# A change to a kernel

A Trainium2 kernel in raw Bass. Each change is traced through the code before it is run; then its result is given, and at the end why.

## The inputs

The reference program's inputs, by name, type and shape:

~~~text
x: float32 [6250, 256]
src: int32 [106250]
dst: int32 [106250]
L0_gnn_W_layer: float32 [256, 256]
L0_gnn_b_layer: float32 [256]
L0_gnn_w_a1: float32 [1, 256]
L0_gnn_b_a1: float32 [1]
L0_gnn_w_a2: float32 [1, 256]
L0_gnn_b_a2: float32 [1]
L0_mix_W_qkv: float32 [256, 768]
L0_mix_b_qkv: float32 [768]
L0_mix_W_out: float32 [256, 256]
L0_mix_b_out: float32 [256]
L0_ffn_router_w: float32 [8, 256]
L0_ffn_w1: float32 [8, 682, 256]
L0_ffn_w2: float32 [8, 256, 682]
L0_ffn_w3: float32 [8, 682, 256]
~~~

## The kernel

This version passes the check below. Parts that the changes do not touch are left out, as marked.

~~~python
from contextlib import ExitStack
import concourse.bass as bass
from concourse import mybir
ALU = mybir.AluOpType
ACT = mybir.ActivationFunctionType
AX = mybir.AxisListType
F32 = mybir.dt.float32
I32 = mybir.dt.int32
BF16 = mybir.dt.bfloat16
P = 128
N = 6250
C = 256
E = 106250
NT = 49
LAST = N - 48 * P
NB = 7
SW = NB * P
HEAD = 6 * P * P
ROWS6 = (E - HEAD) // P
REST6 = E - HEAD - ROWS6 * P
PAD0 = 64
NBK = 49
LAST_KEY = 63 * 256 + 127
KEY_BASE = 1 << 14
GT = 880
G = 4
NG = GT // G
USED = 878
REST = USED - (NG - 1) * G
RING = 8
XR = 10
TW = C + 2
DUMMY = NT * P
F = 682
FH = F // 2
FC = 6
FL = F - 5 * P
NE = 8
LATE = 2
MT = 105
PAIRS = 2 * NT
LEFT = 40
HOT_RING = 10
SLOPE = 0.01
EPS = 1e-5
def build(nc, x, src, dst, w_h, w_hT, b_h, w_a, b_a, w_qkv, w_vT, b_qkv, w_out, b_out, b_cols, w_router, w13, w2, out):
    assert (E + NBK * 127) // P <= USED <= GT <= SW and 0 < REST <= G and ROWS6 < PAD0 and (2 * N + NE * 127) // P <= MT
    ctx = ExitStack()
    with ctx:
        def sem(name):
            return ctx.enter_context(nc.semaphore(name))
        psum_all = ctx.enter_context(nc.psum_tensor("psum", [P, 8 * 512], F32))
        def dram(name, shape, dt):
            return nc.dram_tensor(name, shape, dt).ap()
        table_d = dram("table", [DUMMY + 1, TW], F32)
        mix_d = dram("mix_inputs", [NT, P, 2 * C], F32)
        q2t_d, xnt_d = mix_d[:, :, 0:C], mix_d[:, :, C:2 * C]
        half_d = xnt_d
        xn_d = dram("normalised", [NT * P + 1, C], F32)
        gate_d = dram("gates", [PAIRS * P + 1, 1], F32)
        ACC_W, W2_W, W13_W = NT * TW, NE * FC * C, NE * 2 * 2 * F
        R1, R2, R3, R4 = 0, ACC_W, ACC_W + W2_W, ACC_W + W2_W + W13_W
        arena = ctx.enter_context(nc.sbuf_tensor("arena", [P, 52900], F32))
        at = {1: R1, 2: R2, 3: R3, 4: R4}
        ends = {1: R3, 2: R3, 3: R4, 4: 52900}
        def take(region, width, dt=F32, parts=P):
            a = at[region]
            at[region] += width
            assert at[region] <= ends[region], (region, dict(at))
            v = arena[0:parts, a:a + width]
            return v if dt == F32 else v.bitcast(dt)
        def restart(region):
            at[region] = {1: R1, 2: R2, 3: R3, 4: R4}[region]
        w13_sb = arena[:, R3:R4]
        ident, ones, before, iota = take(4, P), take(4, P), take(4, P), take(4, P)
        zeros = take(4, 2 * TW)
        iota_i = take(4, P, I32)
        a12 = take(4, 2 * NT)
        shift = take(4, 1)
        valid = take(4, NT)
        small = take(4, 64)
        gate = take(4, PAIRS)
        et_i, row_i = take(4, P, I32), take(4, P, I32)
        router = take(4, 2 * NE)
        ohb, prod = arena[:, R1:R1 + GT], arena[:, R1 + GT:R1 + 2 * GT]
        row_t, col_t = take(1, SW, I32), take(1, SW, I32)
        key_t = take(1, SW, I32)
        same_b, ohb_b = key_t[:, 0:GT // 2].bitcast(BF16), key_t[:, GT // 2:GT].bitcast(BF16)
        row_f = take(1, SW)
        turn_t = [take(1, SW) for _ in range(2)]
        turn_r = [take(1, SW) for _ in range(2)]
        sign_out = [r[:, h * SW // 2:(h + 1) * SW // 2].bitcast(BF16) for r in turn_r for h in range(2)]
        keys = take(1, SW, I32)
        bound = take(1, NBK)
        above = take(1, NBK + 1)
        spread = take(1, P)
        lane_c, lane_ci = take(1, 1), take(1, 1, I32)
        bits_i, bits = take(1, 7, I32), take(1, 7)
        flip = take(1, 8)
        last_sign = take(1, 2)
        pad_seq, pad_key = take(1, P), take(1, P, I32)
        pad_on = take(1, P)
        pad_n, pad_count = take(1, 1, I32), take(1, 1)
        pad_step = take(1, 1)
        hist = take(1, NT)
        scan = take(1, 2 * (64 + NT))
        tiles_i = take(1, NT, I32)
        first = take(1, 2 * NT)
        edge = take(1, 2)
        bweight = take(1, 1, BF16)[:, 0:1]
        at[2] = at[1]
        QK, VO, H0, ONE, A0 = 0, 2 * C, 3 * C, 4 * C, 4 * C + 1
        WW, HW = 4 * C + 3, C + 3
        wcat = take(2, 2 * WW)
        wnat = take(2, 2 * C)
        wa_sb = take(2, 4)
        wvt_sb, wout_sb = take(2, 2 * C), take(2, 2 * C)
        bias = take(2, WW)
        bias_parts = take(2, H0 // 2, BF16)
        ones_b = take(2, P // 2, BF16)
        at_p = at[2]
        psum = [psum_all[:, i * 512:(i + 1) * 512] for i in range(8)]
        s = {}
        again = {}
        for j in range(8):
            again[f"half_in{j}"] = (f"x_in{j}", 80)
        again["router_in"] = ("x_in9", 16 * len(range(9, NT, XR)))
        again["x2_first"], again["x2_out"] = ("q2t_out0", 16 * len(range(0, NT, 3))), ("q2t_out1", 16 * len(range(1, NT, 3)))
        again["w2_in"] = ("weights_in", 16 * 11)
        for new, old_ in (("names_ready", "iota_ready"), ("gates_turned", "consts_ready"), ("gates_lifted", "pool_lanes"),
                          ("counts_added", "folded"), ("experts_turned", "ones_ready"), ("exps_ready", "zeros_ready"),
                          ("exponents_ready", "spread_ready"), ("counts_ready", "hist_sums"), ("tiles_counted", "first_ready"),
                          ("gates_ready", "rows_ready"), ("sources_ready", "edges_cleared"), ("places_ready", "pool_filled")):
            again[new] = (old_, 1)
        again["gates_out"] = ("edges_in", 96)
        for new, old_ in (("hot_by_vector", "a12_ready"), ("steps_ready", "q2_ready"), ("hot_used", "k2_ready")):
            again[new] = (old_, NT)
        again["xn_out"], again["xn_left"] = ("x_in8", 80), ("q2t_out2", 16 * len(range(2, NT, 3)))
        for new, old_ in (("y_done", "h_done"), ("yo_ready", "h_taken"), ("gate_done", "qk_done"),
                          ("xs_turned", "q2_turned"), ("xst_ready", "q2t_ready"), ("up_done", "xn_turned"),
                          ("logits_done", "kn_ready"), ("xn2t_ready", "xnt_ready")):
            again[new] = (old_, NT)
        again["x2_ready"], again["mid_done"] = ("x2_ready", 0), ("mid_done", 0)
        def after(name, value):
            return value + again[name][1]
        def S(name):
            name = again.get(name, (name, 0))[0]
            if name not in s:
                s[name] = sem(name)
            return s[name]
        def due(value):
            return not isinstance(value, int) or value > 0
        class Order:
            def __init__(self, eng, name):
                self.eng, self.name, self.n = eng, name, 0
            def __call__(self, ins):
                self.n += 1
                ins.then_inc(S(self.name), 1)
                return ins
        def phase(eng, k):
            eng.drain().then_inc(S("stage_done"), 1)
            eng.wait_ge(S("stage_done"), 5 * k)
# ... lines 163 to 214 left out
        MS = 2
# ... lines 216 to 219 left out
        MR, LOADS = 46, 8
        EARLY_HALVES = 4
# ... lines 222 to 234 left out
        passed, et_lane = take(4, NE), take(4, 1)
        token_i, token = take(4, PAIRS, I32), take(4, PAIRS)
        spare_i, spare = take(4, 1, I32), take(4, 1)
        from_i, value_i = take(4, P, I32), take(4, P, I32)
        gate_t = take(4, P)
        slot_gate = [take(4, 1) for _ in range(4)]
        restart(1)
        xs = [take(1, C) for _ in range(2)]
        xst = [take(1, C) for _ in range(2)]
        before_experts = at[1]
        top = take(1, PAIRS)
        hit, masked2 = take(1, NT * NE), take(1, NT * NE)
        best = take(1, NT)
        below = take(1, NT * NE + NT)
        chosen, ranks = take(1, NE * PAIRS), take(1, NE * PAIRS)
        pos_f, pos_i = take(1, PAIRS), take(1, PAIRS, I32)
        place_i, place = take(1, 2 * PAIRS, I32), take(1, 2 * PAIRS)
        zsum, den2 = take(1, NT), take(1, NT)
        twice, empty = take(1, MT), take(1, MT)
        lane_hot = [take(1, 2 * P) for _ in range(HOT_RING)]
        tile_step = [take(1, 2 * (MT + 1)) for _ in range(HOT_RING)]
        tile_back, step_sums, doubled = take(1, PAIRS), take(1, MT + 1), take(1, MT)
        assert at[1] <= R1 + LEFT * TW
        at[1] = before_experts
        sig = [take(1, FC * P) for _ in range(2)]
        silu = take(1, FC * P)
        up_end = [take(1, P) for _ in range(2)]
        PW = 11 * P
        picked = [take(1, 2 * PW) for _ in range(2)]
        gg = [take(1, FC * P) for _ in range(2)]
        yo = [take(1, C) for _ in range(2)]
        w2_sb = arena[:, R2:R3]
        def ds(i, n=1):
            return slice(i, i + n) if isinstance(i, int) else bass.ds(i, n)
        def tile_of(t, j):
            return t[j] if isinstance(j, int) else t[bass.ds(j, 1), :, :].rearrange("a p c -> (a p) c")
        block = ctx.enter_context(nc.Block())
        from_here = dict(at)
        rows_ps = cols_ps = psum_all[:, 0:SW]
        sums_ps = psum_all[:, SW:SW + NT + 1]
        qk_ps, h_ps, q2t_ps, xnt_ps = psum[4], psum[5], psum[6][:, C:2 * C], psum[7][:, 0:C]
        edge_ps = psum_all[0:NT, SW + NT + 1:SW + NT + 3]
        gram_ps, ksq_ps = [psum[2][:, 0:C + 1], psum[3][:, 0:C + 1]], psum[3][:, C + 1:C + 3]
        gram_all = psum_all.rearrange("p (b c) -> p b c", c=512)[:, 2:4, :]
        def halves(ap, d, h):
            return ap.rearrange("p (g h d) -> p g h d", h=2, d=d)[:, :, h, :]
        PIECES, BATCH = 5, 5
        SLOTS = PIECES * NT + 7
        LANE, GAP, EARLY, BUCKETS = 18, 3, 2, 16
        def dealt(step):
            return 1 + step % 2
        def phase_slots(steps):
            return GAP + sum(dealt(e) for e in range(steps))
        class Slots:
            def __init__(self, emit):
                self.emit, self.n = emit, 0
            def __call__(self, count):
                for _ in range(min(count, SLOTS - self.n)):
                    self.emit(self.n)
                    self.n += 1
        def tile_at(slot, lag):
            i, r = divmod(slot - lag, PIECES)
            return i if r == 0 and 0 <= i < NT else None
        def batch_at(slot, lag):
            b, r = divmod(slot - lag, PIECES * BATCH)
            return b if r == 0 and 0 < b < -(-NT // BATCH) else None
        def k_steps(tiles):
            return 2 * tiles + max(0, tiles - N // P)
        def first_sync(sp):
            sp.wait_ge(S("edges_cleared"), 1)
            for to, of in ((row_t, src), (col_t, dst)):
                sp.dma_start(to[:, 0:HEAD // P], of[0:HEAD].rearrange("(p t) -> p t", p=P)).then_inc(S("edges_in"), 16)
                sp.dma_start(to[0:ROWS6, HEAD // P:SW], of[HEAD:HEAD + ROWS6 * P].rearrange("(p t) -> p t", p=ROWS6))\
                    .then_inc(S("edges_in"), 16)
                sp.dma_start(to[ROWS6:ROWS6 + 1, HEAD // P:HEAD // P + REST6],
                             of[HEAD + ROWS6 * P:E].rearrange("(o t) -> o t", o=1)).then_inc(S("edges_in"), 16)
            def ld(dst_, src_):
                sp.dma_start(dst_, src_).then_inc(S("weights_in"), 16)
            rows = "(k p) n -> p k n"
            x_tiles = x.rearrange("(t p) c -> t p c", p=P)
            def load_x(i):
                sp.dma_start(x_in[i % XR][:, :], x_tiles[i]).then_inc(S(f"x_in{i % XR}"), 16)
            for i in range(BATCH):
                load_x(i)
            ld(wvt_sb.rearrange("p (k n) -> p k n", k=2), w_vT.rearrange(rows, p=P))
            ld(wout_sb.rearrange("p (k n) -> p k n", k=2), w_out.rearrange(rows, p=P))
            ld(wnat.rearrange("p (k n) -> p k n", k=2), w_h.rearrange(rows, p=P))
            ld(wa_sb.rearrange("p (k n) -> p k n", k=2), w_a.rearrange(rows, p=P))
            ld(b_col[:, :], b_cols)
            ld(bo_row[:, :], b_out.unsqueeze(0).to_broadcast([P, C]))
            ld(bias[:, A0:A0 + 2], b_a.unsqueeze(0).to_broadcast([P, 2]))
            ld(wc[:, :, QK:QK + 2 * C], w_qkv[:, 0:2 * C].rearrange(rows, p=P))
            ld(bias[:, QK:QK + 2 * C], b_qkv[0:2 * C].unsqueeze(0).to_broadcast([P, 2 * C]))
            ld(wc[:, :, H0:H0 + C], w_hT.rearrange(rows, p=P))
            ld(bias[:, H0:H0 + C], b_h.unsqueeze(0).to_broadcast([P, C]))
            for i in range(BATCH, XR):
                load_x(i)
# ... lines 332 to 356 left out
        def first_pool(pool):
            pool.iota(iota_i[:, :], pattern=[[1, P]], base=0, channel_multiplier=0)
            pool.iota(lane_ci[:, :], pattern=[[1, 1]], base=0, channel_multiplier=1)
            pool.memset(above[:, 0:1], float(SW))
            pool.memset(above[:, NBK:NBK + 1], float(2 * (SW * P - E) - SW * P) / P)
            pool.memset(spread[:, :], 0.0).then_inc(S("iota_ready"), 1)
            pool.iota(lane_i[:, :], pattern=[[P, NT]], base=0, channel_multiplier=1).then_inc(S("pool_lanes"), 1)
# ... lines 364 to 384 left out
        def first_tensor(pe):
# ... lines 386 to 449 left out
            def turn_all(to, of, sem):
                for b in range(NB):
                    last = nc.tensor.transpose(to[:, b * P:(b + 1) * P], of[:, b * P:(b + 1) * P], ident[:, :])
                    if b in (3, NB - 1):
                        last.then_inc(S(sem), 1)
# ... lines 455 to 459 left out
            pe.wait_ge(S("wcat_ready"), 1)
            slots(LANE)
            pe.wait_ge(S("spread_ready"), 1)
            mm(sums_ps[:, NT:NT + 1], spread[:, :], ones[:, 0:1], start=True, stop=True)
# ... lines 464 to 480 left out
        def tables_early(pe):
            mm = nc.tensor.matmul
            H = GT // 2
# ... lines 484 to 499 left out
        def first_scalar(act):
            a = nc.scalar.activation
            def bucket(b):
                if b > 4:
                    act.wait_ge(S("hist_ready"), b - 4)
                a(sign_out[b % 4], row_f[:, :], ACT.Sign, bias=bound[:, b:b + 1], accum_out=above[:, b:b + 1])\
                    .then_inc(S("hist_ready"), 1)
            def deviations(b):
                t = slice(b * BATCH, min(NT, (b + 1) * BATCH))
                act.wait_ge(S("stats_done"), t.stop)
                var = mean_var.rearrange("p (t c) -> p t c", c=2)[:, t, 1]
                a(std[:, t], var, ACT.Sqrt, bias=eps[:, :]).then_inc(S("std_ready"), 1)
            def piece(s):
# ... lines 513 to 523 left out
                if i is not None:
                    act.wait_ge(S("qk_done"), i + 1)
                    if i > 1:
                        act.wait_ge(S("kn_ready"), i - 1)
                        act.wait_ge(S("kn2_ready"), i - 1)
                    a(k2[i % 2][:, :], qk_ps[:, C:2 * C], ACT.Square, accum_out=k2s[:, i:i + 1]).then_inc(S("k2_ready"), 1)
                i = tile_at(s, 5)
                if i is not None:
                    act.wait_ge(S("qk_done"), i + 1)
                    if i > 1:
                        act.wait_ge(S("q2_turned"), i - 1)
                        act.wait_ge(S("q4_ready"), i - 1)
                    a(q2[i % 2][:, :], qk_ps[:, 0:C], ACT.Square, accum_out=q2s[:, i:i + 1]).then_inc(S("q2_ready"), 1)
                i = tile_at(s, 6)
                if i is not None:
                    act.wait_ge(S("q2_ready"), i + 1)
                    if i > 0:
                        act.wait_ge(S("q4_ready"), i)
                    a(q4[:, :], q2[i % 2][:, :], ACT.Square, accum_out=q4s[:, i:i + 1]).then_inc(S("q4_ready"), 1)
                i = tile_at(s, 2)
                if i is not None:
                    act.wait_ge(S("xn_turned"), i + 1)
                    if i > 2:
                        act.wait_ge(S("h_done"), i - 2)
                        act.wait_ge(S(f"xnt_out{i % 3}"), 16 * (i // 3))
                    a(xnt[i % 3][:, :], xnt_ps, ACT.Copy).then_inc(S("xnt_ready"), 1)
                i = tile_at(s, 8)
                if i is not None:
                    act.wait_ge(S("q2_turned"), i + 1)
                    if i > 2:
                        act.wait_ge(S(f"q2t_out{i % 3}"), 16 * (i // 3))
                    a(q2t[i % 3], q2t_ps, ACT.Copy).then_inc(S("q2t_ready"), 1)
                i = tile_at(s, 8)
                if i is not None:
                    act.wait_ge(S("k_steps"), k_steps(i + 1))
                    if i > 1:
                        act.wait_ge(S("gram_done"), i - 1)
                    a(kn[i % 2][:, :], k2[i % 2][:, :], ACT.Copy, scale=rk[:, i:i + 1]).then_inc(S("kn_ready"), 1)
                i = tile_at(s, 9)
                if i is not None:
                    if i > 1:
                        act.wait_ge(S("gram_done"), i - 1)
                    a(kn2[i % 2][:, :], k2[i % 2][:, :], ACT.Square, scale=rk[:, i:i + 1]).then_inc(S("kn2_ready"), 1)
            slots = Slots(piece)
            act.wait_ge(S("rows_ready"), 1)
            for b in range(1, BUCKETS + 1):
                bucket(b)
            act.wait_ge(S("pool_filled"), 1)
            deviations(0)
            rest = NBK - 1 - BUCKETS
            for j in range(LANE):
                slots(1)
                for b in range(BUCKETS + 1 + j * rest // LANE, BUCKETS + 1 + (j + 1) * rest // LANE):
                    bucket(b)
            act.wait_ge(S("hist_ready"), NBK - 1)
            for k in range(8, 18):
                D = 1 << (k - 8)
                R = turn_r[0]
                slots(EARLY)
                act.wait_ge(S("rows_turned"), 2 * (k - 8) + 1)
                if D < P:
                    a(halves(R[:, 0:512], D, 1), halves(rows_ps[:, 0:512], D, 1), ACT.Copy)
                elif D == P:
                    a(halves(R[:, 0:512], D, 1), halves(rows_ps[:, 0:512], D, 1), ACT.Copy)
                elif D == 2 * P:
                    a(R[:, 256:512], rows_ps[:, 256:512], ACT.Copy)
                else:
                    a(R[:, 384:512], rows_ps[:, 384:512], ACT.Copy)
                act.wait_ge(S("rows_turned"), 2 * (k - 8) + 2)
                if D < P:
                    last = a(halves(R[:, 512:SW], D, 1), halves(rows_ps[:, 512:SW], D, 1), ACT.Copy)
                elif D == P:
                    last = a(R[:, 640:SW], rows_ps[:, 640:SW], ACT.Copy)
                elif D == 2 * P:
                    last = a(R[:, 640:SW], rows_ps[:, 640:SW], ACT.Copy)
                else:
                    last = a(R[:, 512:SW], rows_ps[:, 512:SW], ACT.Copy)
                last.then_inc(S("rows_lifted"), 1)
                slots(phase_slots(k - 7) - EARLY)
                T = turn_t[0]
                slots(EARLY)
                act.wait_ge(S("cols_turned"), 2 * (k - 8) + 1)
                a(halves(T[:, 0:512], 64, 1), halves(cols_ps[:, 0:512], 64, 1), ACT.Copy)
                act.wait_ge(S("cols_turned"), 2 * (k - 8) + 2)
                a(halves(T[:, 512:SW], 64, 1), halves(cols_ps[:, 512:SW], 64, 1), ACT.Copy).then_inc(S("cols_lifted"), 1)
                slots(phase_slots(7) - EARLY)
            slots(SLOTS)
            H = GT // 2
            act.wait_ge(S("turned"), 1)
            a(a1_rows[0:NT, :], psum[4][0:NT, 0:P], ACT.Copy).then_inc(S("a1_ready"), 1)
            act.wait_ge(S("same_done"), 1)
            for h in range(2):
                last = a(same[:, h * H:(h + 1) * H], psum[5 + h][:, 0:H], ACT.Copy)
            last.then_inc(S("same_ready"), 1)
            act.wait_ge(S("a1t_done"), 1)
            a(a1t[:, 0:H], psum[4][:, 0:H], ACT.Copy).then_inc(S("a1t_ready"), 1)
        def first_vector(dve, o):
            v = nc.vector
            def stats(i):
                dve.wait_ge(S(f"x_in{i % XR}"), 16 * (i // XR) + 16)
                if i > 0:
                    dve.wait_ge(S("stats_done"), i)
                v.bn_stats(st6[i % 2][:, :], x_in[i % XR][:, :]).then_inc(S("ln_steps"), 1)
                dve.wait_ge(S("ln_steps"), i + 1)
                v.bn_aggr(mean_var[:, 2 * i:2 * i + 2], st6[i % 2][:, :]).then_inc(S("stats_done"), 1)
            def norms(b):
                dve.wait_ge(S("std_ready"), b + 1)
                t = slice(b * BATCH, min(NT, (b + 1) * BATCH))
                v.reciprocal(rstd[:, t], std[:, t]).then_inc(S("norms_ready"), 1)
                dve.wait_ge(S("norms_ready"), 2 * b + 1)
                v.scalar_tensor_tensor(shift_x[:, t], mean_var.rearrange("p (t c) -> p t c", c=2)[:, t, 0], -1.0, rstd[:, t],
                                       ALU.mult, ALU.mult).then_inc(S("norms_ready"), 1)
            def fold():
                dve.wait_ge(S("folded"), 1)
                dve.wait_ge(S("pool_lanes"), 1)
                dve.wait_ge(S("pool_filled"), 1)
                v.tensor_scalar(valid[:, :], lane_i[:, :], float(N), None, ALU.is_lt)
                for c in range(2):
                    v.tensor_reduce(mean_w[:, 2 * c:2 * c + 2], wc[:, c, QK:QK + 2 * C].rearrange("p (m n) -> p m n", m=2), AX.X, ALU.add)
# ... lines 643 to 702 left out
            slots = Slots(piece)
            v.memset(row_t[:, HEAD // P:SW], LAST_KEY - 63 * P)
            v.memset(col_t[:, HEAD // P:SW], DUMMY).then_inc(S("edges_cleared"), 1)
            v.memset(ones[:, :], 1.0).then_inc(S("ones_ready"), 1)
            v.memset(zeros[:, :], 0.0).then_inc(S("zeros_ready"), 1)
# ... lines 708 to 711 left out
            dve.wait_ge(S("v_steps"), o.n)
            v.tensor_scalar(bound[:, :], iota[:, 0:NBK], -float(P), 0.5, ALU.mult, ALU.add)
            for j in range(7):
                last = v.tensor_scalar(bits_i[:, j:j + 1], lane_ci[:, :], j, 1, ALU.logical_shift_right, ALU.bitwise_and)
# ... lines 716 to 723 left out
            o(v.tensor_scalar(flip[:, 7:8], bits[:, 0:1], -2.0, 1.0, ALU.mult, ALU.add))
            o(v.tensor_scalar(pad_step[:, :], lane_c[:, :], 256.0, float(P - 256 * PAD0 - LAST_KEY), ALU.mult, ALU.add))
            dve.wait_ge(S("v_steps"), o.n)
            o(v.tensor_scalar(flip[:, 0:6], flip[:, 0:6], -2.0, 1.0, ALU.mult, ALU.add))
            o(v.tensor_scalar(pad_seq[:, :], iota[:, :], flip[:, 6:7], None, ALU.mult))
            dve.wait_ge(S("v_steps"), o.n)
            o(v.tensor_scalar(pad_on[:, 0:1], bits[:, 0:1], float(1 - P), float(P - 1), ALU.mult, ALU.add))
            dve.wait_ge(S("v_steps"), o.n)
            o(v.tensor_scalar(pad_seq[:, :], pad_seq[:, :], pad_on[:, 0:1], None, ALU.add))
            dve.wait_ge(S("edges_in"), 96)
            v.tensor_copy(row_f[:, :], row_t[:, :]).then_inc(S("rows_ready"), 1)
            o(v.tensor_scalar(key_t[:, :], row_t[:, :], 0x1f80, None, ALU.bitwise_and))
            dve.wait_ge(S("v_steps"), o.n)
            o(v.scalar_tensor_tensor(key_t[:, :], key_t[:, :], float(KEY_BASE), row_t[:, :], ALU.add, ALU.add))
            dve.wait_ge(S("v_steps"), o.n)
            o(v.tensor_scalar(key_t[:, :], key_t[:, :], 13, None, ALU.logical_shift_left))
# ... lines 740 to 742 left out
            def firsts():
                o(v.tensor_scalar(tiles_i[:, :], sums[:, 0:NT], float(P - 1), None, ALU.add))
                dve.wait_ge(S("v_steps"), o.n)
                o(v.tensor_scalar(tiles_i[:, :], tiles_i[:, :], 7, None, ALU.logical_shift_right))
                dve.wait_ge(S("v_steps"), o.n)
                W = 64 + NT
# ... lines 749 to 758 left out
                    .then_inc(S("first_ready"), 1)
                dve.wait_ge(S("first_ready"), 1)
            def negate(ap, by=-1.0):
                return v.tensor_scalar(ap, ap, by, None, ALU.mult)
            def exchange(to, of, lo, hi, pieces):
                v.tensor_tensor(lo(to), lo(of), hi(of), ALU.min)
                o(v.tensor_tensor(hi(to), lo(of), hi(of), ALU.max))
                slots(pieces)
                dve.wait_ge(S("v_steps"), o.n)
            def lift(to, ps, lo, hi, pieces):
                v.tensor_tensor(lo(to), lo(ps), hi(to), ALU.min)
                o(v.tensor_tensor(hi(to), lo(ps), hi(to), ALU.max))
                slots(pieces)
                dve.wait_ge(S("v_steps"), o.n)
            def parts(d):
                return (lambda x: halves(x, d, 0)), (lambda x: halves(x, d, 1))
            def buckets(part):
                if part == 0:
                    o(v.tensor_copy(tile_f[:, :], tile_i[:, :]))
                    o(v.tensor_scalar(bweight[:, :], lane_i[:, 0:1], -1.0, float(NT - 1), ALU.mult, ALU.add))
                elif part == 1:
                    o(v.tensor_scalar(prod[0:NT, :], tile_f[0:NT, :], edge[0:NT, 1:2], None, ALU.is_lt))
                elif part == 2:
                    o(v.scalar_tensor_tensor(ohb[0:NT, :], tile_f[0:NT, :], edge[0:NT, 0:1], prod[0:NT, :], ALU.is_ge, ALU.mult))
                else:
                    v.memset(same_b[0:NT, 0:1], 0.0)
                    v.tensor_copy(ohb_b[0:NT, :], ohb[0:NT, :])
                    v.tensor_tensor(same_b[0:NT, 1:GT], ohb[0:NT, 1:GT], ohb[0:NT, 0:GT - 1], ALU.mult).then_inc(S("tables_ready"), 1)
            cur = key_t.bitcast(F32)
            o(negate(cur.rearrange("p (g c) -> p g c", c=4)[:, :, 0:2]))
            dve.wait_ge(S("v_steps"), o.n)
            turn, done = 0, 0
            for k in range(1, 8):
                for j in range(k - 1, -1, -1):
                    exchange(turn_t[turn], cur, *parts(1 << j), 1 if done >= 28 - LANE else 0)
                    cur, turn, done = turn_t[turn], 1 - turn, done + 1
                    if done == 9:
                        for i in range(7):
                            stats(i)
                    if done == 28 - LANE:
                        norms(0)
                        fold()
                if k < 6:
                    o(negate(cur.rearrange("p (g c) -> p g c", c=4 << k)[:, :, 1 << k:3 << k]))
                elif k == 6:
                    o(negate(halves(cur, 64, 0), flip[:, 7:8]))
                    o(negate(halves(cur, 64, 1), flip[:, 6:7]))
                dve.wait_ge(S("v_steps"), o.n)
            dve.wait_ge(S("hist_ready"), NBK - 1)
            o(v.tensor_tensor(spread[:, PAD0:PAD0 + NBK], above[:, 0:NBK], above[:, 1:NBK + 1], ALU.subtract))
            dve.wait_ge(S("v_steps"), o.n)
            v.tensor_scalar(spread[:, PAD0:PAD0 + NBK], spread[:, PAD0:PAD0 + NBK], 0.5, None, ALU.mult)\
                .then_inc(S("spread_ready"), 1)
            dve.wait_ge(S("hist_sums"), 1)
            o(v.tensor_copy(sums[:, :], sums_ps))
            dve.wait_ge(S("v_steps"), o.n)
            o(v.tensor_copy(pad_n[:, :], sums[:, NT:NT + 1]))
            dve.wait_ge(S("v_steps"), o.n)
            o(v.tensor_scalar(pad_n[:, :], pad_n[:, :], P - 1, None, ALU.bitwise_and))
            dve.wait_ge(S("v_steps"), o.n)
            o(v.tensor_scalar(pad_n[:, :], pad_n[:, :], -1.0, float(P), ALU.mult, ALU.add))
            dve.wait_ge(S("v_steps"), o.n)
            o(v.tensor_scalar(pad_n[:, :], pad_n[:, :], P - 1, None, ALU.bitwise_and))
            dve.wait_ge(S("v_steps"), o.n)
            o(v.tensor_copy(pad_count[:, :], pad_n[:, :]))
            dve.wait_ge(S("v_steps"), o.n)
            o(v.tensor_scalar(pad_on[:, :], pad_seq[:, :], pad_count[:, :], pad_step[:, :], ALU.is_lt, ALU.mult))
            dve.wait_ge(S("v_steps"), o.n)
            o(v.tensor_scalar(pad_key[:, :], pad_on[:, :], float(LAST_KEY + KEY_BASE), None, ALU.add))
            dve.wait_ge(S("v_steps"), o.n)
            o(v.tensor_scalar(pad_key[:, :], pad_key[:, :], 13, DUMMY, ALU.logical_shift_left, ALU.bitwise_or))
            dve.wait_ge(S("v_steps"), o.n)
            o(v.tensor_scalar(cur[PAD0:P, HEAD // P:SW], pad_key[PAD0:P, :].bitcast(F32), flip[PAD0:P, 6:7], None, ALU.mult))
            dve.wait_ge(S("v_steps"), o.n)
            o(negate(cur, flip[:, 0:1]))
            dve.wait_ge(S("v_steps"), o.n)
            dve.sem_inc(S("to_rows"), 1)
            for k in range(8, 18):
                D = 1 << (k - 8)
                to = turn_r[0]
                if k == 8:
                    firsts()
                slots(GAP)
                if k in (10, 11):
                    buckets(2 * (k - 10))
                dve.wait_ge(S("rows_lifted"), k - 7)
                if k == 9:
                    dve.wait_ge(S("rows_turned"), 4)
                    o(v.tensor_copy(edge[0:NT, :], edge_ps))
                if D <= P:
                    w = SW if D < P else 6 * P
                    lift(to[:, 0:w], rows_ps[:, 0:w], *parts(D), dealt(0))
                elif D == 2 * P:
                    lift(to, rows_ps, lambda x: x[:, 512:640], lambda x: x[:, 768:896], 0)
                    lift(to, rows_ps, lambda x: x[:, 0:256], lambda x: x[:, 256:512], dealt(0))
                else:
                    lift(to, rows_ps, lambda x: x[:, 0:384], lambda x: x[:, 512:896], dealt(0))
# ... lines 856 to 869 left out
                dve.sem_inc(S("to_cols"), 1)
                slots(GAP)
                if k in (10, 11):
                    buckets(2 * (k - 10) + 1)
# ... lines 874 to 905 left out
            dve.wait_ge(S("rows_turned"), 2 * 11)
            o(v.tensor_copy(keys.bitcast(F32), rows_ps))
            dve.wait_ge(S("v_steps"), o.n)
            v.tensor_scalar(col_all[:, :], keys[:, 0:GT], 8191, None, ALU.bitwise_and).then_inc(S("cols_ready"), 1)
            v.tensor_scalar(lane_all[:, :], keys[:, 0:GT], 13, 255, ALU.logical_shift_right, ALU.bitwise_and)\
                .then_inc(S("lanes_ready"), 1)
        def mix_scalar(act):
            act.wait_ge(S("gt_copied"), 1)
            nc.scalar.activation(kscale[:, :], ksq_ps, ACT.Sqrt)
            act.wait_ge(S("q4_ready"), NT)
            nc.scalar.activation(fac2[:, :], q4s[:, :], ACT.Sqrt).then_inc(S("roots_ready"), 1)
            act.wait_ge(S("a1t_done"), 2)
            nc.scalar.activation(a1t[:, GT // 2:GT], psum[7][:, 0:GT // 2], ACT.Copy).then_inc(S("a1t_ready"), 1)
# ... lines 919 to 933 left out
        def mix_vector(dve, o):
# ... lines 935 to 962 left out
            for ck in range(2):
                last = v.tensor_scalar(kw_sb[:, ck * C:(ck + 1) * C], kw_sb[:, ck * C:(ck + 1) * C], kscale[:, ck:ck + 1],
                                       float(N) ** -0.5, ALU.mult, ALU.mult)
            last.then_inc(S("kw_ready"), 1)
        def tables_tensor(pe):
            mm = nc.tensor.matmul
            H = GT // 2
            pe.wait_ge(S("least_ready"), 1)
            mm(psum[7][:, H:H + 1], ones[0:1, :], small[0:1, 2:3], start=True, stop=True)
            mm(psum[7][:, 0:H], a1_rows[0:NT, :], ohb[0:NT, H:GT], start=True, stop=True).then_inc(S("a1t_done"), 1)
            pe.wait_ge(S("same_ready"), 1)
            for h in range(2):
                last = mm(psum[5 + h][0:1, 0:H], bweight[0:NT, :], ohb_b[0:NT, h * H:(h + 1) * H], start=True, stop=True)
            last.then_inc(S("tables_done"), 1)
        def tables_vector(dve, o):
            v = nc.vector
            H = GT // 2
            dve.wait_ge(S("tables_done"), 1)
            for h in range(2):
                v.tensor_scalar(bt_i[0:1, h * H:(h + 1) * H], psum[5 + h][0:1, 0:H], -float(TW), float((NT - 1) * TW),
                                ALU.mult, ALU.add)
            dve.wait_ge(S("a1t_ready"), 2)
            v.tensor_copy(shift[:, :], psum[7][:, H:H + 1])
        def steady(eng, step, lag):
            for i in range(NG + lag):
                step(i, i % RING, i // RING)
        def mix_at(i):
            m, r = divmod(i - 6, 4)
            return m if r == 0 and 0 <= m < NT else None
        def live(i, lag, n=NG):
            return not isinstance(i, int) or 0 <= i - lag < n
# ... lines 994 to 998 left out
            def step(i, j, k):
                if live(i, 0):
                    if i == RING - 3:
                        pool.wait_ge(S("kw_done"), 1)
                    if due(i - RING + 1):
                        pool.wait_ge(S("pe_step"), i - RING + 5)
                    for q in range(REST if i == NG - 1 else G):
                        t = i * G + q
                        pool.indirect_dma_start(rows_in[j][:, q * TW:(q + 1) * TW], None, table_d[:, :],
                                                bass.IndirectOffsetOnAxis(ap=col_all[:, t:t + 1], axis=0))\
                            .then_inc(S(f"rows_in{j}"), 16)
# ... lines 1010 to 1208 left out
        def pairs(eng, step, lag, n=NT):
            step(0, 0)
            step(1, 1)
            with eng.Fori(1, n // 2) as k:
                step(k * 2, 0)
                step(k * 2 + 1, 1)
            for i in range(n - n % 2, n + lag):
                step(i, i % 2)
        NFULL = N // P
        LAST_LANES = N - NFULL * P
        ROOTS = [range(a, min(a + 3, 45)) for a in range(0, 45, 3)] + [range(45, 47), range(47, 48), range(48, 49)]
        root_of = {t: g for g, tiles in enumerate(ROOTS) for t in tiles}
        root_end = {tiles[-1]: g for g, tiles in enumerate(ROOTS)}
        def normalised_at(i):
            return [t for g, tiles in enumerate(ROOTS) for t in tiles if tiles[-1] + 1 + t - tiles[0] == i]
# ... lines 1224 to 1226 left out
            def load_mix(m):
                sp.dma_start(mix_in[m % MS][:, 0:2 * C], mix_d[m]).then_inc(S(f"mix_in{m % MS}"), 16)
                sp.dma_start(mix_b[m % MS], x_tiles[m]).then_inc(S(f"mix_in{m % MS}"), 16)
            def load(i):
                if i >= MR:
                    sp.wait_ge(S("x2_first"), after("x2_first", 16 * (NT - MR)))
                    sp.wait_ge(S("xn2_ready"), i - MR + 1)
                sp.dma_start(half[i % MR], half_d[i]).then_inc(S(f"half_in{i % LOADS}"), 16)
            def store(i):
                sp.dma_start(out_tiles[i], half[i % MR]).then_inc(S("x2_first" if i < NT - MR else "x2_out"), 16)
            def weights(e):
                sp.dma_start(w2_sb[:, e * FC * C:(e + 1) * FC * C], w2[:, e * FC * C:(e + 1) * FC * C]).then_inc(S("w2_in"), 16)
# ... lines 1239 to 1253 left out
            def store_rows(t, n):
                sp.wait_ge(S("xn2_ready"), t + n)
                sp.dma_start(xn_rows[:, t:t + n, :], acc_tiles[:, t:t + n, 0:C]).then_inc(S("xn_out" if t < LEFT else "xn_left"), 16)
# ... lines 1257 to 1285 left out
            def turn(t):
                pe.wait_ge(S("xn2_ready"), t + 1)
                if t > 1:
                    pe.wait_ge(S("xn2t_ready"), after("xn2t_ready", t - 1))
                row = acc[:, t * TW:t * TW + C]
                nc.tensor.transpose(psum[2 + t % 2][:, 0:P], row[:, 0:P], ident[:, :])
                nc.tensor.transpose(psum[2 + t % 2][:, P:C], row[:, P:C], ident[:, :]).then_inc(S("xn2_turned"), 1)
            def route(t):
                pe.wait_ge(S("xn2t_ready"), after("xn2t_ready", t + 1))
                for c in range(2):
                    last = mm(psum[4][:, t * NE:(t + 1) * NE], xn2t[t % 2][:, c * P:(c + 1) * P],
                              router[:, c * NE:(c + 1) * NE], start=(c == 0), stop=(c == 1))
                last.then_inc(S("logits_done"), 1)
# ... lines 1299 to 1322 left out
            def copy(t):
                act.wait_ge(S("xn2_turned"), t + 1)
                if t > 1:
                    act.wait_ge(S("logits_done"), after("logits_done", t - 1))
                a(xn2t[t % 2][:, :], psum[2 + t % 2][:, 0:C], ACT.Copy).then_inc(S("xn2t_ready"), 1)
# ... lines 1328 to 1353 left out
        def route_vector(dve, o):
            v = nc.vector
            acc3 = acc.rearrange("p (t c) -> p t c", c=TW)
            def step(ins):
                o(ins)
                dve.wait_ge(S("v_steps"), o.n)
            v.memset(eps2[:, :], EPS)
            v.tensor_scalar(nidx[:, :], iota[:, 0:NE], -1.0, float(NE), ALU.mult, ALU.add)
            o(v.memset(lane_ends[:, 0:1], 0.0))
            step(v.tensor_scalar(rden[:, :], acc3[:, :, C], 1e-30, None, ALU.max))
# ... lines 1364 to 1370 left out
            L = psum[4][:, 0:NT * NE]
            L3 = L.rearrange("p (t e) -> p t e", e=NE)
            lane_of, tile_of_pair = place[:, 0:PAIRS], place[:, PAIRS:2 * PAIRS]
            def bc(ap):
                return ap.unsqueeze(2).to_broadcast([P, NT, NE])
# ... lines 1376 to 1389 left out
            def count():
# ... lines 1391 to 1396 left out
                dve.wait_ge(S("counts_added"), after("counts_added", 1))
                step(v.tensor_scalar(etile_i[:, :], psum[6][:, 0:NE], float(P - 1), None, ALU.add))
                step(v.tensor_scalar(etile_i[:, :], etile_i[:, :], 7, None, ALU.logical_shift_right))
                step(v.tensor_copy(etile[:, :], etile_i[:, :]))
                step(v.tensor_tensor_scan(eend[:, :], ones[:, 0:NE], etile[:, :], 0.0, ALU.mult, ALU.add))
                step(v.tensor_tensor(estart[:, :], eend[:, :], etile[:, :], ALU.subtract))
                o(v.tensor_scalar(passed[:, :], eend[:, :], float(NT * P + 1), spare[:, :], ALU.add, ALU.is_le))
                step(v.scalar_tensor_tensor(offset[:, :], estart[:, :], float(P), psum[6][:, NE:2 * NE], ALU.mult, ALU.add))
                step(v.scalar_tensor_tensor(offset[:, :], offset[:, :], -1.0, lane_ends[:, 0:NE], ALU.add, ALU.subtract))
                v.tensor_reduce(et_lane[:, :], passed[:, :], AX.X, ALU.add).then_inc(S("tiles_counted"), 1)
# ... lines 1407 to 1415 left out
            def one_hots(t):
                r = t % HOT_RING
                if t >= HOT_RING:
                    dve.wait_ge(S("hot_used"), after("hot_used", t - HOT_RING + 1))
                for k in range(2):
                    q = k * NT + t
                    last = v.tensor_scalar(lane_hot[r][:, k * P:(k + 1) * P], iota[:, :], lane_of[:, q:q + 1], token[:, q:q + 1],
                                           ALU.is_equal, ALU.mult)
                last.then_inc(S("hot_by_vector"), 1)
            def gates():
                dve.wait_ge(S("exps_ready"), after("exps_ready", 1))
                step(v.tensor_reduce(zsum[:, :], below[:, 0:NT * NE].rearrange("p (t e) -> p t e", e=NE), AX.X, ALU.add))
                second = below[:, NT * NE:NT * NE + NT]
                step(v.scalar_tensor_tensor(den2[:, :], zsum[:, :], 1e-9, second, ALU.mult, ALU.add))
                step(v.tensor_scalar(den2[:, :], den2[:, :], 1.0, None, ALU.add))
                step(v.reciprocal(gate[:, 0:NT], den2[:, :]))
                v.tensor_tensor(gate[:, NT:2 * NT], gate[:, 0:NT], second, ALU.mult).then_inc(S("gates_ready"), 1)
            def sources():
                dve.wait_ge(S("hot_used"), after("hot_used", NT))
                step(v.tensor_copy(step_sums[:, :], psum[5][:, 0:MT + 1]))
                step(v.tensor_tensor(doubled[:, :], step_sums[:, 1:MT + 1], step_sums[:, 0:MT], ALU.subtract))
                v.tensor_scalar(value_i[:, 0:MT], doubled[:, :], 0.5, None, ALU.mult)
                step(v.tensor_scalar(twice[:, :], doubled[:, :], 2 * NT * P + 1.0, -float(NT * P), ALU.is_ge, ALU.mult))
                v.scalar_tensor_tensor(from_i[:, 0:MT], doubled[:, :], 0.5, twice[:, :], ALU.mult, ALU.add).then_inc(S("sources_ready"), 1)
                dve.wait_ge(S("sources_ready"), after("sources_ready", 1))
                step(v.tensor_scalar(empty[:, :], from_i[:, 0:MT], 0.0, spare[:, :], ALU.is_equal, ALU.mult))
                step(v.scalar_tensor_tensor(row_i[:, 0:MT], from_i[:, 0:MT], -1.0, empty[:, :], ALU.add, ALU.add))
# ... lines 1443 to 1472 left out
            for t in range(NT):
                if t == 3:
                    dve.wait_ge(S("experts_turned"), after("experts_turned", 1))
                    o(v.tensor_scalar(et_i[0:1, :], psum[6][0:1, 2 * NE:2 * NE + P], float(NE - 1), None, ALU.min))
                one_hots(t)
            gates()
            sources()
        def route_pool(pool):
            pool.iota(token_i[:, :], pattern=[[P, PAIRS]], base=1, channel_multiplier=1)
            pool.iota(spare_i[:, :], pattern=[[P, 1]], base=NT * P + 1, channel_multiplier=1).then_inc(S("names_ready"), 1)
            pool.wait_ge(S("xn_out"), after("xn_out", 16 * (LEFT // 2)))
            pool.wait_ge(S("xn_left"), after("xn_left", 16 * len(range(LEFT, NT, 2))))
            pool.wait_ge(S("sources_ready"), after("sources_ready", 1))
            expert_rows(pool, 0)
        def expert_rows(pool, i):
            if i > 1:
                pool.wait_ge(S("xs_turned"), after("xs_turned", i - 1))
            pool.indirect_dma_start(xs[i % 2][:, :], None, xn_d[:, :], bass.IndirectOffsetOnAxis(ap=from_i[:, i:i + 1], axis=0))\
                .then_inc(S(f"xs_in{i % 2}"), 16)
        def expert_gates(pool, i):
            pool.indirect_dma_start(slot_gate[i % 4][:, :], None, gate_d[:, :], bass.IndirectOffsetOnAxis(ap=value_i[:, i:i + 1], axis=0))\
                .then_inc(S(f"gate_in{i % 4}"), 16)
        def experts_tensor(pe):
            mm = nc.tensor.matmul
            def turn(i):
                pe.wait_ge(S(f"xs_in{i % 2}"), i // 2 * 16 + 16)
                if i > 0:
                    pe.wait_ge(S("xst_ready"), after("xst_ready", i))
                nc.tensor.transpose(psum[7][:, 0:P], xs[i % 2][:, 0:P], ident[:, :])
                nc.tensor.transpose(psum[7][:, P:C], xs[i % 2][:, P:C], ident[:, :]).then_inc(S("xs_turned"), 1)
            def product(to, i, weights):
                for c in range(2):
                    last = mm(to, weights(c), xst[i % 2][:, c * P:(c + 1) * P], start=(c == 0), stop=(c == 1))
                return last
            def hidden(i):
                gate_ps, mid_ps, up_ps = psum[3 * (i % 2)], psum[3 * (i % 2) + 1], psum[3 * (i % 2) + 2]
                def chunk(m, j):
                    return lambda c: picked[i % 2][:, c * PW + (5 * m + j) * P:c * PW + (5 * m + j + 1) * P]
                def ends(c):
                    return picked[i % 2][:, c * PW + 10 * P:(c + 1) * PW]
# ... lines 1513 to 1527 left out
            def output(i, e):
                pe.wait_ge(S("gg_ready"), i + 1)
                if i == 0:
                    pe.wait_ge(S("w2_in"), after("w2_in", 16 * NE))
                else:
                    pe.wait_ge(S("yo_ready"), after("yo_ready", i))
                for c in range(FC):
                    last = mm(psum[6][:, 0:C], gg[i % 2][:, c * P:(c + 1) * P],
                              w2_sb[:, bass.ds(e * (FC * C) + c * C, C)], start=(c == 0), stop=(c == FC - 1))
                last.then_inc(S("y_done"), 1)
            def expert(i):
                return pe.value_load(et_i[0:1, i:i + 1], min_val=0, max_val=NE - 1)
# ... lines 1540 to 1554 left out
            def weighted(i):
                act.wait_ge(S("y_done"), after("y_done", i + 1))
                if i > 1:
                    act.wait_ge(S(f"added{i % 2}"), i // 2 * 16)
                act.wait_ge(S(f"gate_in{i % 4}"), i // 4 * 16 + 16)
                a(yo[i % 2][:, :], psum[6][:, 0:C], ACT.Copy, scale=slot_gate[i % 4][:, :]).then_inc(S("yo_ready"), 1)
# ... lines 1561 to 1583 left out
            def pick(i):
                e = dve.value_load(et_i[0:1, i:i + 1], min_val=0, max_val=NE - 1)
                if i > 1:
                    dve.wait_ge(S("up_done"), after("up_done", i - 1))
                of = w13_sb[:, bass.ds(e * (4 * F), 4 * F)].rearrange("p (k m n) -> p k m n", k=2, m=2)
                to = picked[i % 2].rearrange("p (k n) -> p k n", k=2)
                v.tensor_copy(to[:, :, 0:10 * P].rearrange("p k (m n) -> p k m n", m=2), of[:, :, :, FL:F])
                v.tensor_copy(to[:, :, 10 * P:PW].rearrange("p k (m n) -> p k m n", m=2), of[:, :, :, 0:P // 2])                    .then_inc(S("picked"), 1)
# ... lines 1592 to 1616 left out
            def add(i):
                pool.wait_ge(S("yo_ready"), after("yo_ready", i + 1))
                if i > 0:
                    pool.wait_ge(S(f"added{(i - 1) % 2}"), (i - 1) // 2 * 16 + 16)
                pool.indirect_dma_start(out[:, :], bass.IndirectOffsetOnAxis(ap=row_i[:, i:i + 1], axis=0), yo[i % 2][:, :], None,
                                        compute_op=ALU.add).then_inc(S(f"added{i % 2}"), 16)
# ... lines 1623 to 1633 left out
        def _(sp):
            first_sync(sp)
            phase(sp, 1)
            route_sync(sp)
            phase(sp, 3)
        @block.gpsimd
        def _(pool):
            first_pool(pool)
            pool.drain().then_inc(S("stage_done"), 1)
            gather_pool(pool)
            phase(pool, 2)
            route_pool(pool)
            pool.sem_inc(S("stage_done"), 1)
            pool.wait_ge(S("stage_done"), 15)
            experts_pool(pool)
        @block.vector
        def _(dve):
            o = Order(dve, "v_steps")
            first_vector(dve, o)
            mix_vector(dve, o)
            tables_vector(dve, o)
            phase(dve, 1)
            gather_vector(dve)
            phase(dve, 2)
            route_vector(dve, o)
            phase(dve, 3)
            experts_vector(dve)
        @block.tensor
        def _(pe):
            first_tensor(pe)
            tables_tensor(pe)
            mix_tensor(pe)
            phase(pe, 1)
            gather_tensor(pe)
            phase(pe, 2)
            route_tensor(pe)
            phase(pe, 3)
            experts_tensor(pe)
        @block.scalar
        def _(act):
            first_scalar(act)
            mix_scalar(act)
            phase(act, 1)
            gather_scalar(act)
            phase(act, 2)
            route_scalar(act)
            phase(act, 3)
            experts_scalar(act)
def kernel(**inputs):
# ... lines 1683 to 1710 left out
    for name, a in named.items():
        arrays[f"in_{name}"] = _np.ascontiguousarray(a)
        args.append(nc.dram_tensor(f"in_{name}", a.shape, _mybir.dt.from_np(a.dtype), kind="ExternalInput").ap())
    args.append(nc.dram_tensor("out", (NT * P + P, C), F32, kind="ExternalOutput").ap())
# ... lines 1715 to 1718 left out
~~~

## The check

Each version is built for the chip and then run in the instruction-level simulator with its race detector on. The run must end, and the outputs must be finite and agree with the reference within bounds. A version can fail by a data race, a semaphore race, a deadlock, NaN or inf, wrong values, a read of memory that it has not written, or a refusal by the build. The simulator fills memory that was never written with NaN and refuses most reads of bytes that still belong to an earlier tile.

## Change 1, to the kernel above

~~~diff
--- before.py
+++ after.py
@@ -91,6 +91,7 @@
         turn_r = [take(1, SW) for _ in range(2)]
         sign_out = [r[:, h * SW // 2:(h + 1) * SW // 2].bitcast(BF16) for r in turn_r for h in range(2)]
         keys = take(1, SW, I32)
+        beyond = keys.bitcast(F32)
         bound = take(1, NBK)
         above = take(1, NBK + 1)
         spread = take(1, P)
@@ -280,7 +281,7 @@
             return ap.rearrange("p (g h d) -> p g h d", h=2, d=d)[:, :, h, :]
         PIECES, BATCH = 5, 5
         SLOTS = PIECES * NT + 7
-        LANE, GAP, EARLY, BUCKETS = 18, 3, 2, 16
+        LANE, GAP, EARLY, BUCKETS, OWN_BUCKETS = 18, 3, 2, 16, 6
         def dealt(step):
             return 1 + step % 2
         def phase_slots(steps):
@@ -570,12 +571,12 @@
                 bucket(b)
             act.wait_ge(S("pool_filled"), 1)
             deviations(0)
-            rest = NBK - 1 - BUCKETS
+            rest = NBK - 1 - OWN_BUCKETS - BUCKETS
             for j in range(LANE):
                 slots(1)
                 for b in range(BUCKETS + 1 + j * rest // LANE, BUCKETS + 1 + (j + 1) * rest // LANE):
                     bucket(b)
-            act.wait_ge(S("hist_ready"), NBK - 1)
+            act.wait_ge(S("hist_ready"), NBK - 1 - OWN_BUCKETS)
             for k in range(8, 18):
                 D = 1 << (k - 8)
                 R = turn_r[0]
@@ -804,7 +805,15 @@
                     o(negate(halves(cur, 64, 0), flip[:, 7:8]))
                     o(negate(halves(cur, 64, 1), flip[:, 6:7]))
                 dve.wait_ge(S("v_steps"), o.n)
-            dve.wait_ge(S("hist_ready"), NBK - 1)
+            own = range(NBK - OWN_BUCKETS, NBK)
+            for b in own:
+                if b > own[0]:
+                    dve.wait_ge(S("v_steps"), o.n)
+                o(v.tensor_scalar(beyond[:, :], row_f[:, :], b * P - 0.5, 0.0, ALU.is_ge, ALU.add, accum_out=above[:, b:b + 1]))
+            dve.wait_ge(S("v_steps"), o.n)
+            o(v.tensor_scalar(above[:, own[0]:NBK], above[:, own[0]:NBK], 2.0, -float(SW), ALU.mult, ALU.add))
+            dve.wait_ge(S("v_steps"), o.n)
+            dve.wait_ge(S("hist_ready"), NBK - 1 - OWN_BUCKETS)
             o(v.tensor_tensor(spread[:, PAD0:PAD0 + NBK], above[:, 0:NBK], above[:, 1:NBK + 1], ALU.subtract))
             dve.wait_ge(S("v_steps"), o.n)
             v.tensor_scalar(spread[:, PAD0:PAD0 + NBK], spread[:, PAD0:PAD0 + NBK], 0.5, None, ALU.mult)\
~~~

### Trace

**Step 1, the diff in order.**
- Hunk 1 adds the view `beyond = keys.bitcast(F32)` over `keys` (896 words, region 1). No space is taken.
- Hunk 2 adds `OWN_BUCKETS = 6`.
- Hunk 3 alters the ScalarE loop: `rest` goes from 32 to 26, and the wait on `hist_ready` from 48 to 42.
- Hunk 4 adds VectorE work before the `spread` subtraction. Six `tensor_scalar` instructions read `row_f`, write `beyond`, and accumulate into `above[:, b:b + 1]`. One in-place rescale of `above[:, 43:49]` follows, with `v_steps` increments and waits. The VectorE wait on `hist_ready` drops to 42.

**Step 2, which buckets each engine covers.** ScalarE first runs `range(1, BUCKETS + 1)`, which is 1 to 16. In the LANE loop, j = 0 gives range(17 + 0, 17 + 26 // 18) = range(17, 18), so bucket 17. j = 1 gives range(18, 17 + 52 // 18) = range(18, 19), so bucket 18. j = 9 gives range(17 + 13, 17 + 260 // 18) = range(30, 31), so bucket 30. j = 17 gives range(17 + 442 // 18, 17 + 26) = range(41, 43), so buckets 41 and 42. The total is 42 increments. VectorE runs `range(NBK - OWN_BUCKETS, NBK)` = 43 to 48. Columns 1 to 48 are each written once, column 0 and column 49 by the memsets in `first_pool`. There is no hole and no overlap.

**Step 3, `hist_ready`.** Is a wait left that 42 increments cannot meet? `bucket(b)` waits for b - 4, at most 38 at b = 42. The two full waits are `NBK - 1 - OWN_BUCKETS` = 42 in ScalarE and in VectorE. The name is no key or value in `again`. No other printed line waits on it; parts of `first_tensor` and `first_pool` are left out. The printed PE path starts from `spread_ready`. The old threshold of 48 is gone from both printed places.

**Step 4, is the number the same?** ScalarE sums Sign(row - 128b + 0.5), since `bound` is iota times -128 plus 0.5. Rows are integers, so the argument is never 0 and the sum is count_ge - count_lt = 2·count - 896 over `SW` = 896 columns. VectorE tests `row_f >= b * P - 0.5`; for b = 43 that is 5503.5, and a row of 5504 counts while 5503 does not. Sign's argument is +0.5 and -0.5 for the same two. The rescale is `2.0, -float(SW)` under mult, add, which gives 2·count - 896. The padding value is 16255 - 8064 = 8191. It is above every threshold in both forms, and column 49 still carries its correction. The counts and sums of both forms are integers far below 2^24, exact in fp32.

**Step 5, the accumulator form.** The operands are `ALU.is_ge`, then `ALU.add` with 0.0. If the second operation is elementwise, it leaves 0 or 1 unchanged and the accumulator must sum. If it is the reduction operator, it sums from seed 0.0. Both readings give the count. The Trainium skill's VectorE page treats an op that also writes out its accumulator as two engine instructions, a main one and an accumulator read. Input, output and accumulator are all fp32 in SBUF, over 128 partitions, starting at partition 0, so no quadrant mix and no narrow PSUM write arises. The output keeps 896 elements and the accumulator one column. The operands look legal.

**Step 6, who wrote `row_f`?** `v.tensor_copy(row_f[:, :], row_t[:, :]).then_inc(S("rows_ready"), 1)` is not counted by `v_steps`. Could the new VectorE read see stale bytes? The next VectorE instruction is `o(v.tensor_scalar(key_t...))`, followed by `dve.wait_ge(S("v_steps"), o.n)`. The skill gives VectorE a strict FIFO queue, and that later increment fires at the completion of an instruction behind the copy. Dozens of such waits pass during the 28 exchanges. The read is ordered. ScalarE reads `row_f` at the same time, read against read. `ohb` and `prod` cover only the first 1760 words of region 1, inside `row_t` and `col_t` (1792 words), so they do not reach `row_f`.

**Step 7, `beyond` over `keys`.** Is `keys` live at this time? It is allocated after both `turn_r` buffers. The sort holds its data in `key_t` and `turn_t`; `sign_out` lies in `turn_r`; none overlap `keys`. The printed first use of `keys` is `o(v.tensor_copy(keys.bitcast(F32), rows_ps))` after the last column phase, a full overwrite on the same engine after many `v_steps` waits. Its reader then takes `keys[:, 0:GT]` from that write. Lines 163 to 214 could name another view of these words, but no printed line of the first phase uses one. Nothing reads `beyond`, so no unwritten bytes are read. The region 2 views start at `at[2] = at[1]`, beyond `keys`.

**Step 8, order inside the new block.** The merge loop ends with `dve.wait_ge(S("v_steps"), o.n)`. b = 43 runs, then for b = 44 to 48 a wait on the previous increment precedes each write of `beyond`. Thus the output rewrite and the accumulator follow completion. After b = 48 comes a wait, then the in-place rescale reads columns 43 to 48, written by the six instructions. Another wait precedes the subtract. For a same-engine read after write the skill demands a semaphore rather than the DRAIN; each edge here has one. If o.n is m at the loop's end, the six make m + 6, the rescale m + 7, and later waits use the current `o.n`, so none is stale.

**Step 9, `above` across engines.** ScalarE may still be writing columns 1 to 42 while VectorE writes 43 to 48. These are distinct 4-byte words in SBUF, with no bank rule. The subtract reads `above[:, 0:NBK]` and `above[:, 1:NBK + 1]`, columns 0 to 49. ScalarE's part is closed by `hist_ready` at 42, VectorE's by `v_steps`. Columns 0 and 49 come from Pool, and `fold()` has waited for `pool_lanes` and `pool_filled`. Pool's `iota_ready` increment sits on the following `spread` memset; these memsets and the waits are unaltered.

**Step 10, reuse of `turn_r`.** `sign_out` uses `turn_r`, later written by ScalarE copies and VectorE lifts. Both engines now wait for 42, which is the number of all Sign instructions, so every write to `sign_out` is finished before reuse. The new VectorE passes do not write there.

**Step 11, a possible cycle.** The new block waits only for VectorE's own `v_steps`. ScalarE's LANE slots depend on pieces VectorE issued during the sort, ahead of this block. VectorE's slots still number one for each of the last 18 exchanges, and ScalarE still calls `slots(1)` 18 times. The body of `piece` is partly left out, but its issue order is the same. Having six fewer buckets adds no wait to ScalarE. `to_rows` and `spread_ready` come later in time, and nothing VectorE needs for the new block depends on them.

**Step 12, weighing.** No fault was found. The riskiest new access is the accumulator write into `above[:, 43:49]` with its rescale, closed by the `v_steps` waits around `o(v.tensor_scalar(above[:, own[0]:NBK] ...))`. The next is the borrowed `keys`, closed by the full overwrite from `rows_ps`. What remains uncertain is an unseen alias of `keys` or an unseen wait for 48. The forecast is a pass.

Verdict before the run: it passes the check (chance of passing: 90 in 100).

### Result

The version passed the check. It also gave the right result on a Trainium2 chip.

## Why change 1 passed

A near version failed with a data race:

~~~text
RaceCondition: Single-core race (core 0)
WRITE(arena) without proper synchronization with prior op WRITE(arena) which is DVE instruction #155, but this WRITE is only synchronized with DVE instructions through #153.
Prior Instruction I-5447 : DVE TensorScalarPtr wait:S[v_steps]>=61 out=[dt.float32@arena_set+7168:[[52900, 128], [1, 896]], dt.float32@arena_set+8156:[[52900, 128], [1, 1]]] in=[dt.float32@arena_set+2688:[[52900, 128], [1, 896]], 5503.5, 0] op0=AluOpType.is_ge reverse0=False op1=AluOpType.add reverse1=False apply_transpose=False is_tensor_scalar_addr=False is_scalar_tensor_tensor=False is_tensor_tensor_scan=False negate_second_output=False  update:S[v_steps]++1
[cut]
~~~

From that version to this one:

~~~diff
--- before.py
+++ after.py
@@ -808,4 +808,6 @@
             own = range(NBK - OWN_BUCKETS, NBK)
             for b in own:
+                if b > own[0]:
+                    dve.wait_ge(S("v_steps"), o.n)
                 o(v.tensor_scalar(beyond[:, :], row_f[:, :], b * P - 0.5, 0.0, ALU.is_ge, ALU.add, accum_out=above[:, b:b + 1]))
             dve.wait_ge(S("v_steps"), o.n)
~~~

The easiest place to break is the shared scratch output. All six new VectorE `tensor_scalar` instructions, for b = 43 to 48, write the same 896 words of `beyond`, while each accumulates into its own column of `above`.

`if b > own[0]:` with `dve.wait_ge(S("v_steps"), o.n)` makes each of the five later ones wait for the increment of the one before.

The near version lacks those two lines. Its message names as prior write the instruction with 5503.5, that is b = 43, with outputs at 7168 (`keys`, hence `beyond`) and 8156 (`above` column 43). The unsynchronized later write is likely b = 44: its line is cut, but it would write the same 896 words, and column 44 does not meet column 43. So the conflict is write after write on `beyond`, although nothing reads that view.

The deciding rule comes from the message: a rewrite by VectorE must be synchronized with its earlier write of the same words, and program order alone was not accepted.

The other risks close too. The wait after the loop orders the rescale behind the accumulators, the next one orders the subtraction, and `hist_ready` at 42 covers ScalarE's columns 1 to 42. `keys` is overwritten in full from `rows_ps` before it is read. Harm on a chip from the near version: not run.

The trace in hindsight. The forecast was right. Step 8 decided it: a wait precedes each rewrite of `beyond` for b = 44 to 48, the order whose absence the near run reports. The recounts hold: 16 + 26 = 42 ScalarE buckets, six on VectorE, threshold 5503.5, padding 8191, offsets 7168 and 8156.

Step 3 is false in "The printed PE path starts from `spread_ready`": the printed lines have `pe.wait_ge(S("wcat_ready"), 1)` and `slots(LANE)` before it. The verdict does not depend on it.

Step 5 left open how the second operation acts with the accumulator; the result settles that the form builds and gives the right values. Steps 3, 7 and 11 rested partly on left-out lines; no harmful alias of `keys` or wait for 48 showed.

To carry over. When a loop of VectorE instructions is added whose wanted result is the accumulator, check the discarded main output as well: if every trip writes the same scratch words, each trip needs a wait that covers the previous one, or an explicit drain, for this checker, even though nobody reads them.
